# A change to a kernel

A Trainium2 kernel in raw Bass. Each change is traced through the code before it is run; then its result is given, and at the end why.

## The inputs

The reference program's inputs, by name, type and shape:

~~~text
x: float32 [6250, 256]
src: int32 [100000]
dst: int32 [100000]
edge_weight: float32 [100000]
L0_gnn_W0: float32 [256, 256]
L0_gnn_b0: float32 [256]
L0_gnn_g0: float32 [256]
L0_gnn_beta0: float32 [256]
L0_gnn_W1: float32 [256, 256]
L0_gnn_b1: float32 [256]
L0_gnn_g1: float32 [256]
L0_gnn_beta1: float32 [256]
L0_ffn_Wr: float32 [256, 8]
L0_ffn_br: float32 [8]
L0_ffn_ln_g: float32 [8, 256]
L0_ffn_ln_b: float32 [8, 256]
L0_ffn_W1: float32 [8, 256, 1024]
L0_ffn_b1: float32 [8, 1024]
L0_ffn_W2: float32 [8, 1024, 256]
L0_ffn_b2: float32 [8, 256]
L1_gnn_W_self: float32 [256, 256]
L1_gnn_b_self: float32 [256]
L1_gnn_W_msg: float32 [256, 256]
L1_gnn_b_msg: float32 [256]
L1_gnn_ln_gamma: float32 [256]
L1_gnn_ln_beta: float32 [256]
L1_ffn_attention_mask: float32 [8, 1, 1, 512]
L1_ffn_wr: float32 [256, 1]
L1_ffn_br: float32 [1]
L1_ffn_w1: float32 [256, 1024]
L1_ffn_b1: float32 [1024]
L1_ffn_w2: float32 [1024, 256]
L1_ffn_b2: float32 [256]
~~~

## The kernel

This version passes the check below. Parts that the changes do not touch are left out, as marked.

~~~python
from contextlib import ExitStack
import numpy as np
import concourse.bass as bass
from concourse import mybir
ALU = mybir.AluOpType
ACT = mybir.ActivationFunctionType
AX = mybir.AxisListType.X
F32 = mybir.dt.float32
BF16 = mybir.dt.bfloat16
F16 = mybir.dt.float16
U16 = mybir.dt.uint16
I32 = mybir.dt.int32
P = 128
N = 6250
D = 256
# ... lines 16 to 21 left out
EC = 784
# ... lines 23 to 25 left out
GROUPS = 4
SU = GROUPS * EU
HALF, QUARTERS = 4, 4
CH = EC
PLAN = HALF * QUARTERS
PIECES = -(-(E // P + NT) // (2 * PLAN)) * 2 * PLAN
# ... lines 32 to 59 left out
class Chain:
    def __init__(self, eng, sem):
        self.eng, self.sem, self.n, self.base = eng, sem, 0, 0
    def done(self, ins):
        ins.then_inc(self.sem, 1)
# ... lines 65 to 67 left out
    def link(self, ins):
        self.done(ins)
# ... lines 70 to 75 left out
def gate(eng, sem, value, passed):
    eng.wait_ge(sem, value)
    eng.sem_inc(passed, 1)
# ... lines 79 to 91 left out
def sort_edges_and_normalize(p, io, dram):
    nc = p.nc
    with ExitStack() as ctx:
        key = [p.sb(f"key{k}", [P, EC], I32, ctx) for k in range(2)]
        weight = p.edge_weight[:, 0:EC]
# ... lines 97 to 107 left out
        before = p.sb("before16", [P, P], F16, ctx)
# ... lines 109 to 117 left out
        xb = p.xb
# ... lines 119 to 121 left out
        hot = room[:, used:used + U * (CH + 3 * P) // 2].bitcast(F16).rearrange("p (b c) -> p b c", b=U)
# ... lines 123 to 125 left out
        edge_col, edge_lane = (p.edge_weight[:, k * PLACED:(k + 1) * PLACED] for k in range(2))
# ... lines 127 to 136 left out
        scatter = Scatter(p, ctx, dram["table0"], addr[0], rec[0].unsqueeze(2))
        s_wload, s_wT, s_wcopied = s("s_wload"), s("s_wT"), s("s_wcopied")
        s_pool, s_small = s("s_pool"), s("s_small")
        s_lane, s_scaled, s_hot, s_placed, s_whole = (
            s("s_lane"), s("s_scaled"), s("s_hot"), s("s_placed"), s("s_whole"))
# ... lines 142 to 176 left out
        def _(act):
            for k in range(4):
                act.dma_start(wload[:, k, :, :], weights[k].rearrange("(b p) d -> p b d", p=P)).then_inc(s_wload, 16)
            for k in range(4):
                for kb in range(KB):
                    n = k * KB + kb
                    act.wait_ge(s_wT, n + 1)
                    nc.scalar.activation(p.wT[:, k, kb, :], psw[n % 2][:, 0:D], ACT.Copy).then_inc(s_wcopied, 1)
            norm.root(act)
            norm.apply_rest(act, xb, xb)
            with act.Fori(0, PLACED // U) as i:
                for j in range(U):
                    n = U * i + j
                    act.wait_ge(s_lane, n + 1)
                    for part, value in enumerate((edge_high, edge_low)):
                        nc.scalar.activation(hot[:, j, CH + part * P:CH + (part + 1) * P],
                                             hot[:, j, CH + 2 * P:CH + 3 * P], ACT.Copy,
                                             scale=value[:, bass.ds(n, 1)]).then_inc(s_scaled, 1)
            act.wait_ge(s_placed, U + PLACED + 2)
            nc.scalar.activation(p.edge_local[:, 0:CH].rearrange("p (b c) -> p b c", b=2),
                                 placed[0][:, :, 0:CH // 2], ACT.Copy, scale=float(LOW)).then_inc(s_whole, 1)
        @block.sync
        def _(sp):
# ... lines 200 to 209 left out
            load(weight, io["edge_weight"], s_keys1)
# ... lines 211 to 214 left out
            sp.dma_start(xb[:, 0:NT - 1, :], tiles(io["x"], 0, NT - 1)).then_inc(s_x, 16)
            sp.dma_start(xb[0:LAST, NT - 1, :], rows(io["x"], NT - 1, LAST)).then_inc(s_x, 16)
            sp.wait_ge(s_zero, 1)
            zeros = 0
            for name in ("moe_in", "moe_out"):
                flat = dram[name].rearrange("(g r) d -> g (r d)", r=4)
                total = flat.shape[0]
                first = 0 if name.endswith("in") else total - P // 4
                for g in range(first, total, P):
                    n = min(P, total - g)
                    sp.dma_start(flat[g:g + n, :], zero[0:n, :]).then_inc(s_zero, 16)
                    zeros += 1
            send_steps(sp, norm.made(), dram["xn"], xb, s_xnout)
# ... lines 228 to 236 left out
        def _(pe):
            def place(slot, start=False, stop=False):
                for part in range(2):
                    for half in range(2):
                        mm = nc.tensor.matmul(placed[part][:, half, 0:CH // 2],
                                              hot[:, slot, CH + part * P:CH + (part + 1) * P],
                                              hot[:, slot, half * (CH // 2):(half + 1) * (CH // 2)],
# ... lines 244 to 256 left out
            def rank(r):
                k, first, end, slots, order = runs[r]
                pe.wait_ge(s_base, k + 1)
                for t in range(NT):
# ... lines 261 to 265 left out
                    for n, out in enumerate([slot] if end - first == MID else [slot[:, 0, :], slot[:, 1, :]]):
                        cols = slice(first + n * MID, first + (n + 1) * MID)
                        nc.tensor.matmul(out, before[:], mask[:, t % U, cols], start=True, stop=False)
                        mm = nc.tensor.matmul(out, chosen[:, t:t + 1].to_broadcast([TWICE, P]), base[0:TWICE, cols],
# ... lines 270 to 291 left out
            place(0, start=True).then_inc(s_placed, 1)
            with pe.Fori(0, PLACED // U) as i:
                for j in range(U):
                    pe.wait_ge(s_hot, U * i + j + 2)
                    pe.wait_ge(s_scaled, 2 * (U * i + j) + 2)
                    place(j).then_inc(s_placed, 1)
            pe.wait_ge(s_hot, PLACED + 2)
            place(0, stop=True).then_inc(s_placed, 1)
        @block.vector
        def _(dve):
# ... lines 302 to 331 left out
            def rank(r):
# ... lines 333 to 341 left out
                with dve.Fori(0, STEPS) as i:
                    for u in range(U):
# ... lines 344 to 346 left out
                        gate(dve, s_pos, NT * r + t + 1, s_seen)
# ... lines 348 to 368 left out
            nc.vector.memset(weight, 0.0).then_inc(s_keyfill, 1)
            nc.vector.memset(fill, NONE << KEYBITS).then_inc(s_fill, 1)
            nc.vector.memset(xb[:, NT - 1, :], 0.0).then_inc(s_xpad, 1)
# ... lines 372 to 381 left out
            for k in range(U):
                nc.vector.memset(spare[:, k:k + 1], 0.0).then_inc(s_counted, 1)
                nc.vector.memset(spare[:, U + k:U + k + 1], 0.0).then_inc(s_placed, 1)
# ... lines 385 to 397 left out
            c.done(nc.vector.tensor_copy(p.rec1[:].bitcast(F32)[:, :, 1], weight))
# ... lines 399 to 421 left out
            with dve.Fori(0, STEPS) as i:
                for u in range(U):
                    norm.take(flat(xb[:, bass.ds(U * i + u, 1), :]), U * i + u).then_inc(s_dve, 1)
# ... lines 425 to 427 left out
            norm.apply(dve, xb, xb)
            c.done(nc.vector.tensor_copy(numbers, p.chunk_no[:, 0:CH]))
            c.done(nc.vector.memset(p.edge_local[:, CH:], 0.0))
            nc.vector.memset(hot, 0.0).then_inc(s_hot, 1)
            dve.wait_ge(s_hot, 1)
            c.settle()
            dve.wait_ge(s_placed, U + 1)
            with dve.Fori(0, PLACED // U) as i:
                for j in range(U):
                    n = U * i + j
                    dve.wait_ge(s_placed, n + 2)
                    at = bass.ds(n, 1)
                    nc.vector.tensor_scalar(hot[:, j, CH + 2 * P:CH + 3 * P], numbers[:, 0:P], edge_lane[:, at], None,
                                            ALU.is_equal).then_inc(s_lane, 1)
                    nc.vector.tensor_scalar(hot[:, j, 0:CH], numbers, edge_col[:, at], None,
                                            ALU.is_equal).then_inc(s_hot, 1)
            dve.wait_ge(s_placed, U + PLACED + 1)
            nc.vector.memset(hot[:, 0, :], 0.0).then_inc(s_hot, 1)
# ... lines 446 to 448 left out
class RowNorm:
# ... lines 450 to 479 left out
    def apply(self, dve, buf, out):
# ... lines 481 to 483 left out
        with dve.Fori(0, STEPS) as i:
            for u in range(self.BY_DVE):
                t = bass.ds(U * i + u, 1)
                v.tensor_scalar(flat(out[:, t, :]), flat(buf[:, t, 0:D]), self.mean[:, t], self.rstd[:, t],
                                ALU.subtract, ALU.mult).then_inc(self.s_by_dve, 1)
    def apply_rest(self, act, buf, out):
        act.wait_ge(self.s_shift, 1)
        with act.Fori(0, STEPS) as i:
            for u in range(self.BY_DVE, U):
                t = bass.ds(U * i + u, 1)
                self.p.nc.scalar.activation(flat(out[:, t, :]), flat(buf[:, t, 0:D]), ACT.Identity,
                                            bias=self.shift[:, t], scale=self.rstd[:, t]).then_inc(self.s_by_act, 1)
# ... lines 496 to 500 left out
def flat(ap):
    return ap.rearrange("p a d -> p (a d)")
# ... lines 503 to 575 left out
def sum_over_edges(p, source, order, weighted, table, own=None):
    nc, v = p.nc, p.nc.vector
    with ExitStack() as ctx:
        cols = D if weighted else D + 1
        fields = 2 if weighted else 1
        got = p.sb("got", [P, SU, cols], F32, ctx)
        onehot = p.sb("onehot", [P, QUARTERS * HALF, P], F32, ctx)
        spare = p.sb("spare", [P, 4], F32, ctx)
        if weighted:
            banks = [p.ps(f"sums{i}", [P, 512], ctx) for i in range(4)]
            sums = [[banks[2 * half + j // 2][:, j % 2 * D:(j % 2 + 1) * D] for j in range(HALF)]
                    for half in range(2)]
        else:
            banks = [p.ps(f"sums{i}", [P, 512], ctx) for i in range(8)]
            sums = [[banks[half * HALF + j][:, 0:cols] for j in range(HALF)] for half in range(2)]
        s = lambda name: p.sem(name, ctx)
        s_got = [s(f"s_got{h}") for h in range(GROUPS)]
        s_added = [s(f"s_added{j}") for j in range(HALF)]
        s_ready, s_built, s_onehot, s_sum = s("s_ready"), s("s_built"), s("s_onehot"), s("s_sum")
        s_landed, s_free = s("s_landed"), s("s_free")
        if own is not None:
            own_rhs, own_biases = own
            own_row, own_flip = p.sb("own_row", [P, 2, D], F32, ctx), p.sb("own_flip", [P, 2, D], F32, ctx)
            own_bias = p.rec1[0:1, 0:D // 2, :].rearrange("a c f -> a (c f)").bitcast(F32)
            ps_flip = [p.ps(f"own_ps_flip{q}", [P, 512], ctx) for q in range(2)]
            ps_own = [p.ps(f"own_ps{q}", [P, 512], ctx) for q in range(2)]
            banks = banks + ps_flip + ps_own
            s_put, s_flip, s_copied, s_own, s_taken, s_kept = (
                s("own_" + x) for x in ("s_put", "s_flip", "s_copied", "s_own", "s_taken", "s_kept"))
        plan = p.plan[0:1, 0:PIECES // PLAN * (PLAN + QUARTERS)].rearrange("a (g v) -> a g v", v=PLAN + QUARTERS)
        freed = p.plan[0:1, PIECES // PLAN * (PLAN + QUARTERS):]
        if table is not None:
# ... lines 608 to 614 left out
            dense = [take(CH) for k in range(fields)]
            dense_flip = [take(BLOCKS * P, BLOCK) for k in range(fields)]
            chunk, place, above, below = (take(PIECES) for k in range(4))
            reach = [min(BLOCK + NT, PIECES - BLOCK * b) for b in range(BLOCKS)]
            pick = [take(n, BLOCK) for n in reach]
            started = take(PIECES, NT)
            nothing = take(256, 1).bitcast(F16)
            spot = onehot[:].rearrange("p k m -> p (k m)")
            local_i = spot[:, 0:CH].bitcast(I32)
            ended, counts, groups = (spot[0:NT, a:a + n] for a, n in
                                     ((CH, PIECES), (CH + PIECES, P), (CH + PIECES + P, CH // EU)))
            row_i = room[0:1, at:at + PIECES].bitcast(I32)
            at += PIECES
            cell, cell_i = p.sb("cell", [P, 5], F32, ctx), p.sb("cell_i", [P, 2], I32, ctx)
            s_raw, s_dve, s_table, s_dense, s_ended, s_started, s_tiles, s_turned, s_kept_flip, s_low, s_high = (
                s("u_" + x) for x in ("s_raw", "s_dve", "s_table", "s_dense", "s_ended", "s_started", "s_tiles", "s_turned",
                                      "s_kept_flip", "s_low", "s_high"))
            s_pick, s_picked, s_plan, s_placed, s_zeroed = (
                s("u_" + x) for x in ("s_pick", "s_picked", "s_plan", "s_placed", "s_zeroed"))
            early = 2 * fields * CH
            parts = [(0, 512), (512, PIECES)]
            count_row = banks[1][0:1, PIECES - 512:PIECES - 512 + CH // EU]
        block = ctx.enter_context(nc.Block())
        STEP = 2 * PLAN
        STEPE = PIECES // STEP
        PER = STEP // HALF
        assert STEPE > NT // 2
        def over_steps(eng, step):
            if own is None:
                with eng.Fori(0, STEPE) as i:
                    step(i, 0)
            else:
                with eng.Fori(0, NT // 2) as i:
                    step(i, 2)
                for i in range(NT // 2, STEPE):
                    step(i, NT % 2 if i == NT // 2 else 0)
        @block.sync
        def _(sp):
            if table is not None:
                sp.dma_start(raw, table.rearrange("(p q) a -> p q a", p=P)).then_inc(s_raw, 16)
                sp.wait_ge(s_plan, 3)
            def step(i):
                _, used = nc.values_load_multi_w_load_instructions(
                    freed[:, bass.ds(GROUPS * i, GROUPS)], (mybir.EngineType.SP,), min_val=0, max_val=PIECES // HALF,
                    skip_runtime_bounds_check_because="the table counts groups of four pieces, from one up")
                for h in range(GROUPS):
                    if not (isinstance(i, int) and h < 2):
                        sp.wait_ge(s_sum, at_least_one(sp, used[h], PIECES // HALF))
                        sp.sem_inc(s_free, 1)
                    gate(sp, s_got[h], 16 * EU * i + 16 * EU, s_landed)
            step(0)
            with sp.Fori(1, CH // SU) as i:
                step(i)
        @block.scalar
        def _(act):
            if table is not None:
                for k in range(fields):
                    act.wait_ge(s_turned, k + 1)
                    for a, n, bank in ((0, 512, 6), (512, BLOCKS * P - 512, 7)):
                        nc.scalar.activation(dense_flip[k][:, a:a + n], banks[bank][0:BLOCK, 0:n],
                                             ACT.Copy).then_inc(s_kept_flip, 1)
                def clear(a, b):
                    nc.scalar.activation(room[:, a:b], p.eps[:].to_broadcast([P, b - a]), ACT.Copy,
                                         scale=0.0).then_inc(s_zeroed, 1)
                clear(0, early)
# ... lines 680 to 700 stand in the diff
        def _(pool):
            if not weighted:
                pool.wait_ge(s_ready, 1)
            if table is not None:
                pool.wait_ge(s_table, 1)
            for g in range(CH // EU):
                if g >= GROUPS:
                    pool.wait_ge(s_free, g - GROUPS + 1)
                for c in range(EU * g, EU * (g + 1)):
                    pool.indirect_dma_start(got[:, c % SU, 0:D], None, source,
                                            bass.IndirectOffsetOnAxis(ap=p.edge_row[:, c:c + 1], axis=0)
                                            ).then_inc(s_got[g % GROUPS], 16)
        @block.tensor
        def _(pe):
            if table is not None:
                pe.wait_ge(s_ended, 2)
                for half, (a, b) in enumerate(parts):
                    nc.tensor.matmul(banks[half][:, 0:b - a], p.ones[0:NT, :], ended[:, a:b], start=True, stop=True)
                nc.tensor.matmul(count_row, p.ones[0:NT, 0:1], groups, start=True, stop=True).then_inc(s_tiles, 1)
                def turn(k):
                    for b in range(BLOCKS):
                        last = nc.tensor.transpose(banks[6 + b // 4][0:BLOCK, b % 4 * P:(b % 4 + 1) * P],
                                                   dense[k][:, b * BLOCK:(b + 1) * BLOCK], p.ident[:])
                    last.then_inc(s_turned, 1)
                pe.wait_ge(s_dense, fields)
                turn(0)
                pe.wait_ge(s_started, 2)
                for half, (a, b) in enumerate(parts):
                    last = nc.tensor.matmul(banks[4 + half][:, 0:b - a], counts, ended[:, a:b], start=True, stop=True)
                last.then_inc(s_low, 1)
                pe.wait_ge(s_kept_flip, 2)
                if weighted:
                    turn(1)
                    pe.wait_ge(s_kept_flip, 4)
                pe.wait_ge(s_pick, BLOCKS + 1)
                for k in range(fields):
                    for half, (a, b) in enumerate(parts):
                        nc.tensor.matmul(banks[2 * k + half][:, 0:b - a], nothing[:, 0:P], nothing[:, 0:b - a],
                                         start=True, stop=False)
                for b in range(BLOCKS):
                    first, end = BLOCK * b, BLOCK * b + reach[b]
                    for k in range(fields):
                        for half, (a, z) in enumerate(parts):
                            lo, hi = max(first, a), min(end, z)
                            if lo < hi:
                                last = nc.tensor.matmul(banks[2 * k + half][:, lo - a:hi - a], dense_flip[k][:, b * P:(b + 1) * P],
                                                        pick[b][:, lo - first:hi - first], start=False,
                                                        stop=(b == BLOCKS - 1 or (half == 0 and end >= z)))
                last.then_inc(s_picked, 1)
                for half, (a, b) in enumerate(parts):
                    last = nc.tensor.matmul(banks[6 + half][:, 0:b - a], counts, started[:, a:b], start=True, stop=True)
                last.then_inc(s_high, 1)
                pe.wait_ge(s_plan, 3)
            pe.wait_ge(s_ready, 1)
            def step(i, owns):
                for k in range(PER):
                    if k % QUARTERS == 0:
                        turn = flat(plan[:, bass.ds(2 * i + k // QUARTERS, 1), :])
                        _, where = nc.values_load_multi_w_load_instructions(
                            turn[:, 0:PLAN], (mybir.EngineType.PE,), min_val=0, max_val=SU - 1,
                            skip_runtime_bounds_check_because="the plan holds remainders by SU")
                        _, need = nc.values_load_multi_w_load_instructions(
# ... lines 763 to 769 stand in the diff
                        mm = nc.tensor.matmul(sums[k % 2][j], onehot[:, (k % QUARTERS) * HALF + j, :],
                                              flat(got[:, bass.ds(where[n % PLAN], 1), :]), start=True, stop=True)
                        q = n // (STEP // 2)
                        if n % (STEP // 2) == 3 and q < owns:
                            mm.then_inc(s_sum, 1)
                            pe.wait_ge(s_put, 2 * i + q + 1)
                            for kb in range(KB):
                                last = nc.tensor.transpose(ps_flip[q][:, kb * P:(kb + 1) * P],
                                                           own_row[:, q, kb * P:(kb + 1) * P], p.ident[:])
                            last.then_inc(s_flip, 1)
                        elif j == HALF - 1:
                            mm.then_inc(s_sum, 1)
                        if n % (STEP // 2) == 11 and q < owns:
                            pe.wait_ge(s_copied, 2 * i + q + 1)
                            for kb in range(KB):
                                nc.tensor.matmul(ps_own[q][:, 0:D], own_flip[:, q, kb * P:(kb + 1) * P],
                                                 own_rhs[kb], start=(kb == 0), stop=False)
                            nc.tensor.matmul(ps_own[q][:, 0:D], p.ones[0:1, :], own_bias[:], start=False,
                                             stop=True).then_inc(s_own, 1)
            over_steps(pe, step)
        @block.vector
        def _(dve):
            def unpack(c):
                dve.wait_ge(s_raw, 16)
                whole = p.edge_local[:, 0:CH]
                if not weighted:
                    c.link(v.tensor_tensor(whole, whole, raw[:, :, 0], ALU.add))
                    c.link(v.tensor_copy(raw[:, :, 0], whole))
                v.tensor_single_scalar(p.edge_row[:], raw[:, :, 0], (1 << KEYBITS) - 1, ALU.bitwise_and).then_inc(s_table, 1)
                c.link(v.tensor_single_scalar(local_i, raw[:, :, 0], KEYBITS, ALU.arith_shift_right))
                v.tensor_copy(dense[0], local_i).then_inc(s_dense, 1)
                if weighted:
                    v.tensor_copy(dense[1], raw[:, :, 1].bitcast(F32)).then_inc(s_dense, 1)
            def ends_of_tiles(c):
                whole, at_start, at_end = cell[0:NT, 0:2], cell[0:NT, 2:3], cell[0:NT, 3:4]
                number = p.chunk_no[0:NT, :]
                c.done(v.memset(nothing, 0.0))
                c.link(v.tensor_copy(cell_i[0:NT, :], p.bounds[0:NT, order, :]))
                c.link(v.tensor_single_scalar(cell_i[0:NT, :], cell_i[0:NT, :], 7, ALU.arith_shift_right))
                c.done(v.tensor_copy(whole, cell_i[0:NT, :]))
                c.done(v.tensor_tensor(cell[0:NT, 4:5], p.bounds[0:NT, order, 1:2], p.bounds[0:NT, order, 0:1], ALU.subtract))
                c.done(v.tensor_scalar(groups, number[:, 0:CH // EU], float(EU), float(EU - 1), ALU.mult, ALU.add))
                c.settle()
                c.done(v.tensor_tensor(at_start, whole[:, 0:1], p.part_no[0:NT, :], ALU.add))
                c.done(v.tensor_scalar(at_end, whole[:, 1:2], p.part_no[0:NT, :], 1.0, ALU.add, ALU.add))
                v.tensor_scalar(groups, groups, whole[:, 1:2], None, ALU.is_ge).then_inc(s_ended, 1)
                c.settle()
                v.tensor_scalar(ended, number, at_end, None, ALU.is_ge).then_inc(s_ended, 1)
            def tiles_of_pieces(c):
                number = p.chunk_no[0:NT, :]
                v.tensor_scalar(counts, p.ones[0:NT, :], cell[0:NT, 4:5], None, ALU.mult).then_inc(s_started, 1)
                v.tensor_scalar(started, number, cell[0:NT, 2:3], None, ALU.is_ge).then_inc(s_started, 1)
                dve.wait_ge(s_tiles, 1)
                for half, (a, b) in enumerate(parts):
                    c.done(v.tensor_tensor(chunk[:, a:b], p.chunk_no[:, a:b], banks[half][:, 0:b - a], ALU.subtract))
                    c.done(v.tensor_scalar(p.tile_of[0][0:1, a:b], banks[half][0:1, 0:b - a], float(NT - 1), None, ALU.min))
                c.done(v.memset(freed[:, 0:2], 1))
                c.done(v.tensor_scalar(freed[:, 2:], p.chunk_no[0:1, 0:CH // EU - 2], float(EU), float(EU - 1), ALU.mult, ALU.add))
                c.settle()
                v.tensor_tensor(freed[:, 2:], freed[:, 2:], count_row[:, 0:CH // EU - 2], ALU.add).then_inc(s_pick, 1)
                for b in range(BLOCKS):
                    v.tensor_scalar(pick[b], chunk[0:BLOCK, BLOCK * b:BLOCK * b + reach[b]], -float(BLOCK * b), p.part_no[0:BLOCK, :],
                                    ALU.add, ALU.is_equal).then_inc(s_pick, 1)
                c.link(v.tensor_scalar(place, chunk, float(P), p.part_no[:], ALU.mult, ALU.add))
                dve.wait_ge(s_low, 1)
                for half, (a, b) in enumerate(parts):
                    c.done(v.tensor_tensor(above[:, a:b], place[:, a:b], banks[4 + half][:, 0:b - a], ALU.is_ge))
                dve.wait_ge(s_pick, 1)
            def plans(c):
                numbers = chunk[0:1, :]
                c.done(v.tensor_single_scalar(freed[:, 2:], freed[:, 2:], 2, ALU.arith_shift_right))
                c.link(v.tensor_scalar(row_i, numbers, 2341.0, None, ALU.mult))
                v.tensor_scalar(freed[:, 2:], freed[:, 2:], 1.0, None, ALU.add).then_inc(s_plan, 1)
                c.link(v.tensor_single_scalar(row_i, row_i, 16, ALU.arith_shift_right))
                v.scalar_tensor_tensor(out=plan[:, :, 0:PLAN], in0=row_i.rearrange("a (g v) -> a g v", v=PLAN), scalar=-float(SU),
                                       in1=numbers.rearrange("a (g v) -> a g v", v=PLAN), op0=ALU.mult,
                                       op1=ALU.add).then_inc(s_plan, 1)
                dve.wait_ge(s_plan, 2)
                last = numbers.rearrange("a (g q j) -> a g q j", q=QUARTERS, j=HALF)[:, :, :, HALF - 1]
                quarter = row_i[:, 0:PIECES // HALF].rearrange("a (g q) -> a g q", q=QUARTERS)
                c.link(v.tensor_scalar(quarter, last, 9363.0, None, ALU.mult))
                c.link(v.tensor_single_scalar(quarter, quarter, 16, ALU.arith_shift_right))
                v.tensor_scalar(plan[:, :, PLAN:], quarter, 1.0, None, ALU.add).then_inc(s_plan, 1)
                dve.wait_ge(s_high, 1)
                for half, (a, b) in enumerate(parts):
                    c.done(v.tensor_tensor(below[:, a:b], place[:, a:b], banks[6 + half][:, 0:b - a], ALU.is_lt))
                c.settle()
                c.link(v.tensor_tensor(above, above, below, ALU.mult))
                for half, (a, b) in enumerate(parts):
                    c.done(v.scalar_tensor_tensor(out=p.edge_local[:, a:b], in0=banks[half][:, 0:b - a], scalar=1.0,
                                                  in1=above[:, a:b], op0=ALU.add, op1=ALU.mult))
                    if weighted:
                        c.done(v.tensor_copy(p.edge_weight[:, a:b], banks[2 + half][:, 0:b - a]))
                c.done(v.memset(p.edge_local[:, PIECES:], 0.0))
                if weighted:
                    c.done(v.memset(p.edge_weight[:, PIECES:], 0.0))
# ... lines 866 to 882 stand in the diff
                v.memset(got[:, :, D:D + 1], 1.0).then_inc(s_ready, 1)
            if table is not None:
                c = Chain(dve, s_dve)
                ends_of_tiles(c)
                unpack(c)
# ... lines 888 to 894 stand in the diff
            else:
                v.memset(spare[:, 2:4], 0.0).then_inc(s_added[HALF - 1], 1)
                dve.wait_ge(s_zeroed, 3)
            with dve.Fori(0, PIECES // PLAN) as g:
                _, tile_regs = nc.values_load_multi_w_load_instructions(
                    p.tile_of[0][0:1, bass.ds(PLAN * g, PLAN)], (mybir.EngineType.DVE,),
                    min_val=0, max_val=NT - 1,
                    skip_runtime_bounds_check_because="the table counts the tiles that ended, and is cut at NT - 1")
                for k in range(QUARTERS):
                    turn = dve.snap(QUARTERS * g + k + 1)
                    dve.wait_ge(s_sum, turn)
                    for j in range(HALF):
                        if j == 0:
                            dve.wait_ge(s_added[HALF - 1], turn + 1)
                        else:
# ... lines 910 to 916 stand in the diff
        self.p, self.rhs, self.cols, self.put, self.take, self.then = p, rhs, cols, put, take, then
        n = len(rhs)
        self.slots = p.sb("pr_rows", [P, U, n, D], F32, ctx)
        self.flip = p.sb("pr_flip", [P, U, n * D], F32, ctx)
        self.spare = p.sb("pr_spare", [P, 6], F32, ctx)
        self.ps_flip = [p.ps(f"pr_psflip{i}", [P, 512], ctx) for i in range(4)]
        self.ps_out = [p.ps(f"pr_psout{i}", [P, 512], ctx) for i in range(4)]
        self.s_put, self.s_flip, self.s_copied, self.s_out, self.s_taken = (
            p.sem(f"pr_{x}", ctx) for x in ("s_put", "s_flip", "s_copied", "s_out", "s_taken"))
    def steps(self, eng, tile):
        with eng.Fori(0, STEPS - 1) as i:
            self.i = i
            for u in range(U):
                tile(U * i + u, u, U)
        self.i = STEPS - 1
        for u in range(U):
            tile(U * (STEPS - 1) + u, u, U - 1 - u)
    PUT, FLIP = 4, 2
    def dve(self, dve, c):
        p, n = self.p, len(self.rhs)
        follows = self.then is not None
        def put(t, u):
            for ins in self.put(t, [self.slots[:, u, k, :] for k in range(n)]):
                ins.then_inc(self.s_put, 1)
        for k in range(3):
            p.nc.vector.memset(self.spare[:, k:k + 1], 0.0).then_inc(self.s_taken, 1)
        for t in range(self.PUT):
            put(t, t)
        def tile(t, u, more):
            if u == 0 and follows:
                if isinstance(self.i, int):
                    c.leave(STEPS - 1)
                else:
                    c.enter(self.i, U)
            dve.wait_ge(self.s_out, t + 1)
            self.take(t, self.ps_out[BANK[u]]).then_inc(self.s_taken, 1)
            if more >= self.PUT:
                put(t + self.PUT, (u + self.PUT) % U)
            if follows:
                dve.wait_ge(self.s_taken, t + 4)
                c.done(self.then(t))
        self.steps(dve, tile)
        c.settle()
        dve.wait_ge(self.s_taken, NT + 3)
    def pe(self, pe):
        nc, n = self.p.nc, len(self.rhs)
        def flip(t, u):
            pe.wait_ge(self.s_put, n * t + n)
            pe.wait_ge(self.s_copied, t + 1)
            for k in range(n):
                for kb in range(KB):
                    last = nc.tensor.transpose(self.ps_flip[BANK[u]][:, (k * KB + kb) * P:(k * KB + kb + 1) * P],
                                               self.slots[:, u, k, kb * P:(kb + 1) * P], self.p.ident[:])
            last.then_inc(self.s_flip, 1)
        for t in range(self.FLIP):
            flip(t, t)
        def tile(t, u, more):
            if more >= self.FLIP:
                flip(t + self.FLIP, (u + self.FLIP) % U)
            pe.wait_ge(self.s_copied, t + 4)
            pe.wait_ge(self.s_taken, t + 1)
            for k in range(n):
                for kb in range(KB):
                    last = nc.tensor.matmul(self.ps_out[BANK[u]][:, 0:self.cols],
                                            self.flip[:, u, (k * KB + kb) * P:(k * KB + kb + 1) * P],
# ... lines 982 to 984 left out
    def act(self, act):
        nc, n = self.p.nc, len(self.rhs)
        for k in range(3):
            nc.scalar.activation(self.spare[:, 3 + k:4 + k], self.p.eps[:], ACT.Copy).then_inc(self.s_copied, 1)
        def tile(t, u, more):
            act.wait_ge(self.s_flip, t + 1)
            nc.scalar.activation(self.flip[:, u, :], self.ps_flip[BANK[u]][:, 0:n * D], ACT.Copy).then_inc(self.s_copied, 1)
# ... lines 992 to 1010 left out
def gnn_dense(p, wk, mean_of_edges, row_bias, gamma, beta, func, residual, copy, scatters):
    nc, v = p.nc, p.nc.vector
    with ExitStack() as ctx:
        deg = p.sb("g_deg", [P, NT], F32, ctx)
        norm, norm2 = RowNorm(p, ctx), RowNorm(p, ctx)
        def put(t, slots):
            a, x = flat(p.acc[:, bass.ds(t, 1), 0:D]), flat(p.xb[:, bass.ds(t, 1), :])
# ... lines 1018 to 1021 left out
        def take(t, psum):
            plus = row_bias[:] if mean_of_edges else flat(p.xb[:, bass.ds(t, 1), :])
            return v.tensor_tensor(flat(p.acc[:, bass.ds(t, 1), 0:D]), psum[:, 0:D], plus, ALU.add)
        def then(t):
            return norm.take(flat(p.acc[:, bass.ds(t, 1), 0:D]), t)
# ... lines 1027 to 1033 left out
        if scatters is not None:
# ... lines 1035 to 1037 left out
        def _(dve):
# ... lines 1039 to 1044 left out
            def center(t, u):
                v.scalar_tensor_tensor(out=centered[:, u, :], in0=flat(p.acc[:, bass.ds(t, 1), 0:D]),
                                       scalar=norm.mean[:, bass.ds(t, 1)], in1=gamma[:], op0=ALU.subtract,
                                       op1=ALU.mult).then_inc(s_centered, 1)
            def scale(t, u):
# ... lines 1050 to 1054 left out
            scale(0, 0)
            def tile(t, u, more):
                x = flat(p.acc[:, bass.ds(t, 1), 0:D])
                if more >= 1:
                    scale(t + 1, (u + 1) % U)
                dve.wait_ge(s_active, t + 1)
                if residual is not None:
# ... lines 1062 to 1065 left out
                if residual is not None:
# ... lines 1067 to 1074 left out
            if residual is not None:
                c.settle()
                norm2.finish(dve, c)
                norm2.apply(dve, p.acc, p.xb)
# ... lines 1079 to 1082 left out
        def _(act):
            pr.act(act)
            norm.root(act)
            with act.Fori(0, STEPS) as i:
                for u in range(U):
                    act.wait_ge(s_scaled, U * i + u + 1)
                    out = flat(p.xb[:, bass.ds(U * i + u, 1), :]) if residual is None else active[:, u, :]
                    nc.scalar.activation(out, scaled[:, u, :], func).then_inc(s_active, 1)
            if residual is not None:
                norm2.root(act)
                norm2.apply_rest(act, p.acc, p.xb)
        if scatters is not None:
# ... lines 1095 to 1097 left out
        if residual is None:
            @block.sync
            def _(sp):
                send_steps(sp, [(s_active, U)], copy, p.xb, s_copy)
                sp.wait_ge(s_copy, 16 * STEPS)
        else:
            @block.sync
            def _(sp):
                sp.wait_ge(pr.s_taken, NT + 3)
# ... lines 1107 to 1117 left out
def route_to_experts(p):
    nc, v = p.nc, p.nc.vector
    with ExitStack() as outer:
        logits = p.sb("r_logits", [P, NT, EX], F32, outer)
        with ExitStack() as ctx:
            def put(t, slots):
                return [v.tensor_copy(slots[0], flat(p.xb[:, bass.ds(t, 1), :]))]
            def take(t, psum):
                return v.tensor_tensor(flat(logits[:, bass.ds(t, 1), :]), psum[:, 0:EX], p.br[:], ALU.add)
            def then(t):
                return p.norm_in.take(flat(p.xb[:, bass.ds(t, 1), :]), t)
# ... lines 1129 to 1143 left out
        with ExitStack() as ctx:
# ... lines 1145 to 1154 left out
            def wide(ap):
                return ap.unsqueeze(2).to_broadcast([P, NT, EX])
# ... lines 1157 to 1164 left out
            def _(dve):
                c = Chain(dve, s_dve)
                c.link(v.tensor_scalar(expert[:, 0, :], p.iota[:, 0:EX], -float(EX), None, ALU.add))
                c.link(v.tensor_copy(expert[:, 1:NT, :], expert[:, 0:1, :].to_broadcast([P, NT - 1, EX])))
# ... lines 1169 to 1176 left out
                for k, hot in enumerate((hot0, hot1)):
# ... lines 1178 to 1181 left out
                    c.link(v.tensor_tensor(hot[:], expert[:], wide(first[:]), ALU.is_equal))
                    if k == 0:
                        c.link(v.tensor_scalar(cap[:], hot[:], -2.0, 1.0, ALU.mult, ALU.add))
# ... lines 1185 to 1188 left out
                for hot in (hot0, hot1):
                    c.done(v.tensor_tensor(hot[:], hot[:], wide(valid[:]), ALU.mult))
# ... lines 1191 to 1198 left out
                for k, hot in enumerate((hot0, hot1)):
                    c.link(v.tensor_tensor(tmp[:], hot[:], place[:], ALU.mult))
# ... lines 1201 to 1211 left out
def dispatch(p, into, places, choices):
    nc = p.nc
    with ExitStack() as ctx:
# ... lines 1215 to 1218 left out
        def _(dve):
            norm.apply(dve, p.xb, p.xb)
        @block.scalar
        def _(act):
            norm.apply_rest(act, p.xb, p.xb)
        @block.gpsimd
        def _(pool):
            for t in range(NT):
                i, u = divmod(t, U)
# ... lines 1228 to 1231 left out
                for k in range(choices):
                    pool.indirect_dma_start(into[0:places, :], bass.IndirectOffsetOnAxis(ap=p.place_i[:, k, t:t + 1], axis=0),
                                            p.xb[:, t, :], None, bounds_check=places - 1,
                                            oob_is_err=False).then_inc(s_sent, 16)
            pool.wait_ge(s_sent, 16 * choices * NT)
def combine(p, source, choices, share, norm, sent, normed):
    nc, v = p.nc, p.nc.vector
    with ExitStack() as ctx:
# ... lines 1240 to 1246 left out
        def _(dve):
            c = Chain(dve, s_dve)
            with dve.Fori(0, STEPS) as i:
                c.enter(i, U * per_tile)
                for u in range(U):
                    t = U * i + u
                    x = flat(p.acc[:, bass.ds(t, 1), 0:D])
# ... lines 1254 to 1265 left out
            norm.apply(dve, p.acc, p.xb)
        @block.sync
        def _(sp):
# ... lines 1269 to 1276 left out
            send_steps(sp, norm.made(), normed, p.xb, s_sent)
# ... lines 1278 to 1288 left out
        def _(act):
            norm.root(act)
            norm.apply_rest(act, p.acc, p.xb)
def ffn(p, source, result, count, weights, experts, func, scatters):
    nc, v = p.nc, p.nc.vector
    W1, W2, b1, b2 = weights
    with ExitStack() as ctx:
        wslots = 2 if experts else 1
        size = wslots * KB * H
        if experts:
            room = p.xb[:].rearrange("p t d -> p (t d)")
# ... lines 1300 to 1314 left out
        s_flip, s_xT, s_up, s_act, s_down, s_y = (s(n) for n in ("s_flip", "s_xT", "s_up", "s_act", "s_down", "s_y"))
        s_seen, s_zero = s("s_seen"), s("s_zero")
        if scatters is not None:
# ... lines 1318 to 1333 left out
        def _(sp):
# ... lines 1335 to 1364 left out
            for t in (2, 3):
                sp.wait_ge(s_flip, t - 1)
                load_x(t, t - 2)
            if experts:
                (third,) = plan(2, 1)
                gate(sp, s_up, UPS, s_seen)
                load_w1(0, *third)
            def tile(t, k, uses, left):
                if left > 4:
                    sp.wait_ge(s_flip, t + 3)
                    load_x(t + 4, k)
                gate(sp, s_down, t + 1, s_seen)
# ... lines 1377 to 1392 left out
        def _(pe):
            def flip(t, k, uses):
# ... lines 1395 to 1399 left out
                last.then_inc(s_flip, 1)
# ... lines 1401 to 1442 left out
        def _(act):
            def tile(t, k, uses, left):
                if experts:
                    e = expert(act, t)
                for j in range(HB):
                    bias = flat(b1[:, bass.ds(e, 1), j:j + 1]) if experts else b1[:, j:j + 1]
# ... lines 1449 to 1453 left out
        def _(dve):
            def evacuate(t, k, uses):
                if experts:
                    e = expert(dve, t)
                dve.wait_ge(s_flip, t + 1)
                for kb in range(KB):
                    if experts:
                        ins = v.tensor_scalar(xT[:, k, kb, :], ps_x[k][:, kb, :], p.ln_g[:, kb, bass.ds(e, 1)],
                                              p.ln_b[:, kb, bass.ds(e, 1)], ALU.mult, ALU.add)
                    else:
                        ins = v.tensor_copy(xT[:, k, kb, :], ps_x[k][:, kb, :])
                    ins.then_inc(s_xT, 1)
# ... lines 1466 to 1468 left out
            def tile(t, k, uses, left):
# ... lines 1470 to 1476 left out
                for blk in range(2):
                    bias = flat(b2[:, bass.ds(e, 1), :]) if experts else b2[:]
                    v.tensor_tensor(y[:, k, blk, :], ps_y[k][:, blk, :], bias, ALU.add).then_inc(s_y, 1)
            over_tiles(dve, tile)
        if scatters is not None:
# ... lines 1482 to 1484 left out
def modulate_half(p, pair, out, weights):
    nc, v = p.nc, p.nc.vector
    with ExitStack() as outer:
        weight = p.share[:, 0, :]
# ... lines 1489 to 1491 left out
        s_weights, s_base, s_kept = (p.sem("h_" + n, outer) for n in ("s_weights", "s_base", "s_kept"))
        with ExitStack() as ctx:
            def put(t, slots):
                return [v.tensor_copy(slots[0], flat(p.xb[:, bass.ds(t, 1), :]))]
# ... lines 1496 to 1510 left out
            def _(pool):
                for i in range(STEPS):
                    own = p.acc[:, U * i:U * i + U, 0:D]
                    nc.gpsimd.tensor_tensor(own, own, p.xb[:, U * i:U * i + U, :], ALU.add).then_inc(s_base, 1)
            @block.sync
            def _(sp):
                x_dram, base_dram = (pair.rearrange("(t p) (c d) -> c p t d", p=P, c=2)[c] for c in range(2))
                for i in range(STEPS):
                    t = slice(U * i, U * i + U)
                    sp.dma_start(x_dram[:, t, :], p.xb[:, t, :]).then_inc(s_kept, 16)
                sp.dma_start(w1[:], W1.rearrange("(b p) h -> p b h", p=P)).then_inc(s_weights, 16)
                sp.dma_start(w2[:], W2.rearrange("(b p) d -> p b d", p=P)).then_inc(s_weights, 16)
                for i in range(STEPS):
                    t = slice(U * i, U * i + U)
                    sp.wait_ge(s_base, i + 1)
                    sp.dma_start(base_dram[:, t, :], p.acc[:, t, 0:D]).then_inc(s_kept, 16)
                    if i < STEPS - 1:
                        sp.dma_start(tiles(out, U * i, U * i + U), p.acc[:, t, 0:D]).then_inc(s_kept, 16)
                sp.dma_start(tiles(out, U * (STEPS - 1), NT - 1), p.acc[:, U * (STEPS - 1):NT - 1, 0:D]).then_inc(s_kept, 16)
                sp.dma_start(rows(out, NT - 1, LAST), p.acc[0:LAST, NT - 1, 0:D]).then_inc(s_kept, 16)
        with ExitStack() as ctx:
# ... lines 1532 to 1572 left out
            def _(sp):
                sp.wait_ge(s_weights, 32)
                sp.wait_ge(s_kept, 16 * (3 * STEPS + 1))
            @block.vector
            def _(dve):
                c = Chain(dve, s_dve)
                wi = weight.bitcast(I32)
# ... lines 1580 to 1593 left out
                c.done(v.tensor_copy(five[:, :, 2], weight))
# ... lines 1595 to 1597 left out
                c.done(v.tensor_copy(five[:, :, 1], p.part_no[:, 0:1].to_broadcast([P, NT])))
                c.done(v.tensor_tensor(ties[:], weight, five[:, :, 2], ALU.subtract))
# ... lines 1600 to 1603 left out
                def search(r, values, first):
                    c.link(v.memset(at, first))
                    for n in range(ROUNDS):
                        step = float((WAYS + 1) ** (ROUNDS - 1 - n))
                        c.link(v.tensor_scalar(steps_up[:], p.iota[:, 1:WAYS + 1], step, at, ALU.mult, ALU.add))
                        c.link(v.tensor_tensor(many[:], values.unsqueeze(1).to_broadcast([P, WAYS, NT]),
                                               steps_up[:].unsqueeze(2).to_broadcast([P, WAYS, NT]), ALU.is_ge))
# ... lines 1611 to 1655 left out
                for i in range(STEPS):
                    t = slice(U * i, U * i + U)
                    c.done(v.tensor_tensor(column_hot[:, t, :], p.iota[:, 0:MOD_COLS].unsqueeze(1).to_broadcast([P, U, MOD_COLS]),
                                           high[:, t].unsqueeze(2).to_broadcast([P, U, MOD_COLS]), ALU.is_equal))
                    c.done(v.tensor_tensor(lane_hot[:, t, :], p.iota[:].unsqueeze(1).to_broadcast([P, U, P]),
                                           low[:, t].unsqueeze(2).to_broadcast([P, U, P]), ALU.is_equal))
                    c.settle()
                    v.tensor_tensor(carried[i], column_hot[:, t, :].unsqueeze(2).to_broadcast([P, U, 5, MOD_COLS]),
                                    five[:, t, :].unsqueeze(3).to_broadcast([P, U, 5, MOD_COLS]), ALU.mult).then_inc(s_hot, 1)
# ... lines 1665 to 1675 left out
        with ExitStack() as ctx:
            def held(t):
                room, at = (p.xb, t) if t < 12 else (p.acc, t - 12)
# ... lines 1679 to 1688 left out
            s_flip, s_xT, s_up, s_act, s_down, s_y, s_done, s_zero, s_sent = (
                s(n) for n in ("s_flip", "s_xT", "s_up", "s_act", "s_down", "s_y", "s_done", "s_zero", "s_sent"))
# ... lines 1691 to 1707 left out
            def _(pe):
                def flip(t):
# ... lines 1710 to 1714 left out
                    last.then_inc(s_flip, 1)
# ... lines 1716 to 1760 left out
            def _(dve):
                def enter(t):
                    dve.wait_ge(s_flip, t + 1)
# ... lines 1764 to 1779 left out
INS = ["x", "src", "dst", "edge_weight", "L0_gnn_W0", "L0_gnn_b0", "L0_gnn_g0", "L0_gnn_beta0", "L0_gnn_W1",
# ... lines 1781 to 1786 left out
def build(nc, io, out):
    dram = {name: nc.dram_tensor(name, shape, dt).ap() for name, shape, dt in (
# ... lines 1789 to 1792 left out
    with ExitStack() as ctx:
        p = Program(nc, ctx)
        p.ident, p.before, p.upto, p.ones, p.iota = (p.sb(n, [P, P]) for n in ("ident", "before", "upto", "ones", "iota"))
        p.chunk_no, p.part_no, p.node_no = p.sb("chunk_no", [P, PIECES]), p.sb("part_no", [P, 1]), p.sb("node_no", [P, NT])
        p.eps = p.sb("eps", [P, 1])
        p.acc, p.xb = p.sb("acc", [P, NT, D + 1]), p.sb("xb", [P, NT, D])
        p.edge_row = p.sb("edge_row", [P, CH], I32)
        p.edge_local, p.edge_weight = (p.sb(n, [P, PIECES + PLAN]) for n in ("edge_local", "edge_weight"))
# ... lines 1801 to 1810 left out
        p.plan, p.bounds = p.sb("plan", [P, PIECES // PLAN * (PLAN + QUARTERS) + CH // EU], I32), p.sb("bounds", [P, 2, 2])
# ... lines 1812 to 1848 left out
def kernel(**inputs):
# ... lines 1850 to 1853 left out
    for name in INS:
        a = np.ascontiguousarray(inputs[name])
        arrays[f"in_{name}"] = a
        io[name] = nc.dram_tensor(f"in_{name}", a.shape, mybir.dt.from_np(a.dtype), kind="ExternalInput").ap()
    out = nc.dram_tensor("out", (N, D), F32, kind="ExternalOutput").ap()
    build(nc, io, out)
    r = run_bass_kernel_spmd(nc, [arrays], core_ids=[0])
    return r.results[0]["out"]
~~~

## The check

Each version is built for the chip and then run in the instruction-level simulator with its race detector on. The run must end, and the outputs must be finite and agree with the reference within bounds. A version can fail by a data race, a semaphore race, a deadlock, NaN or inf, wrong values, a read of memory that it has not written, or a refusal by the build. The simulator fills memory that was never written with NaN and refuses most reads of bytes that still belong to an earlier tile. The race detector takes semaphore waits and drains, with what follows from them, as order. Queue order serves between TensorE's matmuls and transposes, except in the row-tile case below; on another engine it does not order a compute instruction's write after an earlier compute instruction's read, whatever the distance. It also counts as data races, when nothing orders them, two engines on one PSUM bank and 32-partition quadrant, reads included; two matmuls from different row tiles of one tiling mode into one bank and quadrant; and two Pool instructions in which different Q7 cores both read or both write the same 16 partitions, the cores being counted from each operand's start partition. A wait on an engine's compute instruction covers its earlier compute instructions. Most reads of SBUF or PSUM bytes last written under another tensor's name are refused, padding included.

## Change 1, to the kernel above

~~~diff
--- before.py
+++ after.py
@@ -680,21 +680,29 @@
                 clear(at, NT * (D + 1))
                 act.wait_ge(s_placed, 1)
                 clear(early, at)
+            def weigh(k, group):
+                act.wait_ge(s_built, group + 1)
+                for j in range(HALF):
+                    hot = onehot[:, (k % QUARTERS) * HALF + j, :]
+                    nc.scalar.activation(hot, hot, ACT.Copy,
+                                         scale=p.edge_weight[:, bass.ds(group * HALF + j, 1)]).then_inc(s_onehot, 1)
             def step(i, owns):
-                for h in range(GROUPS):
-                    q = h // 2
-                    if h % 2 == 0 and q < owns:
+                for k in range(PER):
+                    q, turn = divmod(k, PER // 2)
+                    if turn == 0 and q < owns:
                         nc.scalar.activation(own_row[:, q, :], flat(p.xb[:, bass.ds(2 * i + q, 1), :]),
                                              ACT.Copy).then_inc(s_put, 1)
-                    if q < owns:
-                        if h % 2 == 0:
-                            act.wait_ge(s_flip, 2 * i + q + 1)
-                            nc.scalar.activation(own_flip[:, q, :], ps_flip[q][:, 0:D], ACT.Copy).then_inc(s_copied, 1)
-                        else:
-                            gate(act, s_own, 2 * i + q + 1, s_taken)
-                            nc.scalar.activation(flat(p.xb[:, bass.ds(2 * i + q, 1), :]), ps_own[q][:, 0:D],
-                                                 ACT.Copy).then_inc(s_kept, 1)
-            if own is not None:
+                        act.wait_ge(s_flip, 2 * i + q + 1)
+                        nc.scalar.activation(own_flip[:, q, :], ps_flip[q][:, 0:D], ACT.Copy).then_inc(s_copied, 1)
+                    if turn == QUARTERS - 1 and q < owns:
+                        gate(act, s_own, 2 * i + q + 1, s_taken)
+                        nc.scalar.activation(flat(p.xb[:, bass.ds(2 * i + q, 1), :]), ps_own[q][:, 0:D],
+                                             ACT.Copy).then_inc(s_kept, 1)
+                    weigh(k, PER * i + QUARTERS + k)
+            if weighted:
+                act.wait_ge(s_placed, 1)
+                for k in range(QUARTERS):
+                    weigh(k, k)
                 over_steps(act, step)
                 act.wait_ge(s_kept, NT)
         @block.gpsimd
@@ -763,7 +771,7 @@
                             turn[:, PLAN:], (mybir.EngineType.PE,), min_val=0, max_val=CH // EU,
                             skip_runtime_bounds_check_because="the plan counts groups of EU chunks, from one up")
                     pe.wait_ge(s_landed, at_least_one(pe, need[k % QUARTERS], CH // EU))
-                    pe.wait_ge(s_onehot, PER * i + k + 1)
+                    pe.wait_ge(s_onehot, (HALF if weighted else 1) * (PER * i + k + 1))
                     pe.wait_ge(s_added[HALF - 1], PER * i + k + 1)
                     for j in range(HALF):
                         n = k * HALF + j
@@ -866,17 +874,12 @@
                 c.settle()
                 v.tensor_scalar(p.edge_local[:], p.edge_local[:], 1.0, None, ALU.subtract).then_inc(s_placed, 1)
                 dve.wait_ge(s_placed, 1)
-            def build(k, c, built):
+            def build(k, c):
                 out = onehot[:, k * HALF:(k + 1) * HALF, :]
                 number = p.iota[:].unsqueeze(1).to_broadcast([P, HALF, P])
                 local = p.edge_local[:, bass.ds(c, HALF)].unsqueeze(2).to_broadcast([P, HALF, P])
                 ins = v.tensor_tensor(out, number, local, ALU.is_equal)
-                if weighted:
-                    ins.then_inc(s_built, 1)
-                    dve.wait_ge(s_built, built)
-                    weight = p.edge_weight[:, bass.ds(c, HALF)].unsqueeze(2).to_broadcast([P, HALF, P])
-                    ins = v.tensor_tensor(out, out, weight, ALU.mult)
-                ins.then_inc(s_onehot, 1)
+                ins.then_inc(s_built if weighted else s_onehot, 1)
             if weighted:
                 v.tensor_tensor(own_bias[:], own_biases[0][0:1, :], own_biases[1][0:1, :], ALU.add).then_inc(s_ready, 1)
             else:
@@ -888,7 +891,7 @@
                 tiles_of_pieces(c)
                 plans(c)
             for k in range(QUARTERS):
-                build(k, k * HALF, k + 1)
+                build(k, k * HALF)
             v.memset(spare[:, 0:2], 0.0).then_inc(s_added[HALF - 1], 1)
             if table is None:
                 v.memset(p.acc[:], 0.0).then_inc(s_added[HALF - 1], 1)
@@ -910,7 +913,7 @@
                             dve.wait_ge(s_added[j - 1], turn)
                         a = p.acc[:, bass.ds(tile_regs[k * HALF + j], 1), 0:cols].rearrange("p a d -> p (a d)")
                         v.tensor_tensor(a, a, sums[k % 2][j], ALU.add).then_inc(s_added[j], 1)
-                    build(k, PLAN * (g + 1) + k * HALF, QUARTERS * (g + 1) + k + 1)
+                    build(k, PLAN * (g + 1) + k * HALF)
 BANK = [0, 1, 2, 0, 1, 2, 3]
 class Project:
     def __init__(self, p, ctx, rhs, cols, put, take, then):
~~~

### Trace

1. The diff, hunk by hunk.
 - ACT: adds `weigh(k, group)`, which waits on `s_built`, scales four one-hot slots in place by `p.edge_weight` columns and raises `s_onehot` four times. `step` now runs `PER` quarters instead of `GROUPS`. Four first `weigh` calls come after a wait on `s_placed`. The guard changes from `own is not None` to `weighted`.
 - PE: the `s_onehot` threshold is multiplied by HALF when weighted.
 - DVE `build`: the weight multiply and its wait on `s_built` go. The compare raises `s_built` when weighted, else `s_onehot`.
 - The two callers of `build` lose an argument.

2. Constants. NT = 49 and D = 256. The magic numbers 2341 (65536/28) and 9363 (65536/7) agree with SU = 28 and EU = 7. PLAN = 16, and PIECES divides by 32. With E near 100000, PIECES = 832, STEP = 32, STEPE = 26, PER = 8. The assert 26 > 24 holds. `over_steps` gives i = 0..23 with owns 2, then i = 24 with owns 1 and i = 25 with owns 0.

3. Do the counts on `s_built` match? DVE builds groups 0..3 up front, then `PLAN * (g + 1) + k * HALF`, which is group 4(g+1)+k, for g = 0..51. The last is group 211, so `s_built` ends at 212. ACT weighs groups 0..3, then `PER * i + QUARTERS + k`. For i = 0 that is 4..11, for i = 12 it is 100..107, and for i = 25 it is 204..211, whose last wait is for 212. The slots agree too: the group is congruent to k modulo 4, and `k % QUARTERS` picks the slot on both sides.

4. Does the PE threshold match? Group G is PE's 8i+k. Each weighed group gives four increments, so 4(G+1) means all four slots of G are done. Only ACT raises `s_onehot` when weighted, and only DVE does when unweighted, where the factor is 1. No wait can be met by increments from another engine.

5. Can ACT and PE wait on each other? At i = 0, k = 0, ACT has weighed 0..3. It copies `own_row` and raises `s_put`, then waits for `s_flip` ≥ 1.
 - PE at k = 0 needs `s_onehot` ≥ 4, which is met, and `s_added[3]` ≥ 1, met by the spare memset. It issues the matmuls, raises `s_sum`, sees `s_put` ≥ 1, transposes and raises `s_flip`. ACT proceeds to `s_copied` and `weigh(0, 4)`, waiting for `s_built` ≥ 5.
 - DVE adds group 0 after `s_sum` ≥ 1 and builds group 4. This closes.
 - At k = 2, n = 11, PE waits for `s_copied` ≥ 1, which ACT raised before `weigh(0, 4)`. The matmuls then raise `s_own`.
 - At k = 3 ACT waits for `s_own` ≥ 1. PE needs only groups 0..2 for that, all weighed. `weigh(3, 7)` then needs PE's group 3, weighed up front.
 - At k = 4, q = 1: ACT puts and waits for `s_flip` ≥ 2. PE needs group 4, weighed at ACT's k = 0. At k = 6 PE needs group 6, weighed at ACT's k = 2, and ACT's k = 7 wait on `s_own` ≥ 2 follows.

6. A middle trip, i = 12: ACT enters with groups through 99 weighed, and PE's k = 0 needs group 96. The lead stays four groups. At i = 24 only q = 0 has own work; PE uses the same `q < owns`. At i = 25 there is none, and `s_kept` = 48 + 1 = 49 = NT. No cycle appears.

7. Do PE's other gates lean on the changed chain? Group 2 needs `s_added[3]` ≥ 3: two spare increments plus the add of group 0. That add waits on `s_sum` and `s_added`, never on ACT. SP and Pool depend on `s_sum` and the gathers alone.

8. Onehot hazards. DVE's compare writes a slot, then raises `s_built`; ACT waits for it before reading and writing. PE waits for `s_onehot`. DVE rewrites the slot for G+4 after `dve.wait_ge(s_sum, turn)` with turn = G+1. That increment sits on the group's j = 3 matmul, both in the own branch (`n % 16 == 3` is j = 3) and in the `elif`. PE's matmuls complete in order, per the Trainium skill's TensorE page, so all reads of G are over, and ACT's writes of G precede them. The chain is complete in every direction.

9. The first tenancy of onehot: `spot` holds `ended`, `counts` and `groups` for PE. DVE waits for `s_high` in `plans` before the first build, and ACT touches the slots only after `s_built`. That covers PE's reads.

10. Who writes the moved operand? `p.edge_weight` is written by DVE in `plans`: columns to 832 from PSUM, 832..847 by memset. `c.settle()` and the `s_placed` increment follow, and ACT waits for `s_placed`. The last column read is 211·4+3 = 847, inside PIECES + PLAN = 848.

11. Legality. `hot` is [P, 128] F32 in SBUF and the scale is a [P, 1] F32 pointer, which the Trainium skill's ScalarE page allows. Copy in place uses identical input and output patterns. A one-hot 1.0 times the weight is the weight itself, as before. No PSUM bank is added.

12. The removed `dve.wait_ge(s_built, built)`: did it shelter other DVE work? The adds are chained through `s_added[j - 1]` and `s_added[HALF - 1]`, and `build` reads `edge_local` after `dve.wait_ge(s_placed, 1)`. The unweighted path already had no such wait, and its adds and builds have the same shape. Nothing is exposed.

13. Own buffers. `own_row[q]` is rewritten after ACT's earlier wait on `s_flip`, `own_flip[q]` after `s_own`. `ps_flip` is rewritten after PE saw `s_copied`. `ps_own[q]` is rewritten by PE after the next `s_copied`, which ACT raises after its read of `ps_own`; that wait covers the earlier instruction. The write of `xb` after the put's read is ordered through `s_put`, PE and `s_flip`.

14. Guard names. `own_biases` is used under `if weighted`, so weighted calls have `own`. `s_placed` exists only with a table. Whether a weighted call without a table occurs lies in lines left out; no printed line shows one. The final weighs of 208..211 have no waiter, and the last builds had none before either; the end of the block is not printed.

15. Weighing. No printed line yields a fault. The riskiest new access is ACT's in-place write of a one-hot slot that DVE later rebuilds. It is closed by PE's scaled `s_onehot` wait followed by `dve.wait_ge(s_sum, turn)`. The remaining doubt is the unseen call sites. The forecast is a pass.

Verdict before the run: it passes the check (chance of passing: 87 in 100).

### Result

The version passed the check. It also gave the right result on a Trainium2 chip.

## Why change 1 passed

A near version deadlocked:

~~~text
DeadlockException: Deadlock detected!
simulate(): machine quiescent with 5 timeline(s) still parked — deadlock:
  The program has branches, so an instruction said to be still to come may never run.
  Core 0: ACT is stuck at I-18249 (EventSemaphore, just before kernel.py:687): sum2_u_s_placed (Sem144) is 1 and must be >= 2. Everything found on this core that adds to it has run; DVE I-22416 (TensorScalarPtr, kernel.py:875) is the last in program order.
[cut]
~~~

From that version to this one:

~~~diff
--- before.py
+++ after.py
@@ -701,5 +701,5 @@
                     weigh(k, PER * i + QUARTERS + k)
             if weighted:
-                act.wait_ge(s_placed, 2)
+                act.wait_ge(s_placed, 1)
                 for k in range(QUARTERS):
                     weigh(k, k)
~~~

The easiest place to break is ACT's entry to the weighing. `weigh` reads `p.edge_weight`, which DVE fills late in `plans`. The only printed increment in this function is on the final subtract of `p.edge_local`: `.then_inc(s_placed, 1)`, after `c.settle()`. It happens once, so `act.wait_ge(s_placed, 1)` is both reachable and late enough to cover the weights.

The near version asked for 2. Its message says `sum2_u_s_placed` "is 1 and must be >= 2" and that everything found that adds to it has run, the DVE TensorScalarPtr I-22416 being the last. ACT never reaches `weigh(0, 0)`, so `s_onehot` stays 0. PE then likely parks on `(HALF if weighted else 1) * (PER * i + k + 1)`, and DVE, SP and Pool likely behind it; the message prints only ACT's wait.

Past the entry the counts fit. DVE raises `s_built` 212 times, and ACT's last wait asks for 212. PE waits for four increments per group. DVE rebuilds a slot only after `dve.wait_ge(s_sum, turn)`, by which time PE, and ACT before it, are done with it. The rule is from code and message: a wait must not exceed the increments that can come before it.

The trace in hindsight. The forecast was right. Step 10 carries the entry wait, though it never sets the threshold 1 against the single increment; steps 3, 4 and 8 close the slot hand-offs.

Step 7 has two false statements. The add "waits on `s_sum` and `s_added`, never on ACT": with a table, DVE also meets `dve.wait_ge(s_zeroed, 3)` before the loop, and ACT raises that in its clears. It is harmless, since all three clears precede the weighs: ACT reaches them after its waits on `s_turned`, and only the last also waits for `s_placed` ≥ 1, so none needs a weigh. "SP and Pool depend on `s_sum` and the gathers alone": SP also waits for `s_plan` 3 and Pool for `s_table` 1.

Step 2's edge count agrees with the printed inputs, and 832 pieces is consistent. Step 14's doubt about call sites rests on left-out lines; the pass settles it for the calls made.

To carry over. When work moves to another engine behind an existing semaphore, count every increment that can come before the new wait and compare it with the threshold, then check that the increment follows the writes that the moved work reads.
